# A change to a kernel

A Trainium2 kernel in raw Bass. Each change is traced through the code before it is run; then its result is given, and at the end why.

## The inputs

From the reference program:

~~~python
kernel_name = 'mk_decoder_postln_d1_seqx_r4_7f85cb'
~~~

The reference program's inputs, by name, type and shape:

~~~text
x: float32 [4, 512, 256]
ctx_1024: float32 [4, 1601, 256]
L0_attn_W_in: float32 [1024, 256]
L0_attn_conv_w: float32 [512, 1, 4]
L0_attn_conv_b: float32 [512]
L0_attn_W_x: float32 [48, 512]
L0_attn_W_dt: float32 [512, 16]
L0_attn_b_dt: float32 [512]
L0_attn_A_log: float32 [512, 16]
L0_attn_D: float32 [512]
L0_attn_W_out: float32 [256, 512]
L0_xattn_g1: float32 [256]
L0_xattn_b1: float32 [256]
L0_xattn_g2: float32 [256]
L0_xattn_b2: float32 [256]
L0_xattn_Wq: float32 [256, 1024]
L0_xattn_Wkv: float32 [256, 2048]
L0_xattn_Wout: float32 [1024, 256]
L0_ffn_router_w: float32 [8, 256]
L0_ffn_expert_bias: float32 [8]
L0_ffn_w1: float32 [8, 512, 256]
L0_ffn_w3: float32 [8, 512, 256]
L0_ffn_w2: float32 [8, 256, 512]
L0_ffn_sw1: float32 [2, 512, 256]
L0_ffn_sw3: float32 [2, 512, 256]
L0_ffn_sw2: float32 [2, 256, 512]
~~~

## The kernel

This version passes the check below. Parts that the changes do not touch are left out, as marked.

~~~python
from contextlib import ExitStack
import concourse.bass as bass
from concourse import mybir
F32 = mybir.dt.float32
F32R = mybir.dt.float32r
BF16 = mybir.dt.bfloat16
ALU = mybir.AluOpType
ACT = mybir.ActivationFunctionType
AX_X = mybir.AxisListType.X
P = 128
B, S, DM = 4, 512, 256
TT = S // P
KD = DM // P
EPS = 1e-5
DI, NS, DC, DTR = 512, 16, 4, 16
CT = DI // P
BATCHES = [B - 1] + list(range(B - 1))
KEPT = {}
def mamba(nc, *given):
# ... lines 20 to 26 stand in the diff
    for i in range(B):
        passing += [("t", i + 1, k) for k in range(KD)] if i + 1 < B else []
# ... lines 29 to 34 left out
    kept_bc = nc.dram_tensor("m_kept_bc", (B, NS, 2 * S), F32, kind="Internal").ap()
    KEPT.update(x=x, dtu=kept_dtu, y=kept_y, z=kept_z, bc=kept_bc, w_out_t=w_out_t)
    with ExitStack() as ctx:
        def sb(name, shape, dt=F32):
            return ctx.enter_context(nc.sbuf_tensor(name, shape, dt))
        def sem(name):
            return ctx.enter_context(nc.semaphore(name))
        ring = ctx.enter_context(nc.psum_tensor("m_ring", [P, 4, 512], F32))
# ... lines 43 to 62 left out
        x_loaded = sem("m_x_loaded")
        x_in_free = sem("m_x_in_free")
        consts_set = sem("m_consts_set")
# ... lines 66 to 71 left out
        dve_step = sem("m_dve_step")
# ... lines 73 to 82 left out
        bc_kept = sem("m_bc_kept")
# ... lines 84 to 91 left out
        var_ready = sem("m_var_ready")
# ... lines 93 to 97 left out
        def bank(what):
            return ring[:, place[what] % 4]
# ... lines 100 to 104 left out
        def _(sp):
# ... lines 106 to 114 left out
            for i in range(B + 1):
# ... lines 116 to 124 left out
                if i == 1:
                    for j, v in enumerate(gammas):
                        sp.dma_start(gb[:, j], v).then_inc(gammas_loaded, 16)
                    src = ctx_rows[BATCHES[0]]
                    sp.dma_start(rows[:, 0:CTX_T - 1], src[0:(CTX_T - 1) * P].rearrange("(t p) d -> p t d", p=P)
                                 ).then_inc(rows_loaded, 16)
                    sp.dma_start(rows[0:CL, CTX_T - 1], src[(CTX_T - 1) * P:LC]).then_inc(rows_loaded, 16)
                if b >= 0:
# ... lines 133 to 138 stand in the diff
                if 0 <= b < B - 1:
                    sp.wait_ge(dt_ready, b + 1)
# ... lines 141 to 143 left out
                if 0 <= b < B - 1:
                    sp.wait_ge(y0_ready, b + 1)
                    sp.dma_start(kept_y[b], y0[:].rearrange("p c s -> p (c s)")).then_inc(y0_kept, 16)
            sp.wait_ge(z_kept, 16 * (B - 1))
            sp.wait_ge(bc_kept, 32 * B)
            sp.wait_ge(y0_kept, 16 * (B - 1))
            sp.wait_ge(dt_kept, 16 * (B - 1))
# ... lines 151 to 156 stand in the diff
            nc.gpsimd.memset(wdt[:], 0.0).then_inc(consts_set, 1)
            nc.gpsimd.memset(ident[:], 0.0)
            nc.gpsimd.memset(xs_pad[:], 0.0).then_inc(consts_set, 1)
            pool.wait_ge(consts_set, 2)
# ... lines 161 to 239 left out
        def _(dve):
            dve.wait_ge(consts_set, 3)
            dve.wait_ge(w_loaded, 16 * 7)
            steps = [0]
            def step(ins):
                steps[0] += 1
                ins.then_inc(dve_step, 1)
                dve.wait_ge(dve_step, steps[0])
            def convolve(i, j):
                if j == 0 and i > 0:
                    dve.wait_ge(xs_ready, i * CT)
                for c in range(CT):
# ... lines 252 to 254 left out
                    if j == 0:
                        ins = nc.vector.tensor_scalar(cv[:, c], tap, w, None, ALU.mult)
                    else:
# ... lines 258 to 263 stand in the diff
                dve.wait_ge(xd_full, b + 1)
                if b > 0:
                    dve.wait_ge(bc_kept, 32 * b)
# ... lines 267 to 276 left out
            def finish_dt(b):
# ... lines 278 to 284 left out
                nc.vector.tensor_tensor(dt, ew[:], relu_dt[:], ALU.add).then_inc(dt_ready, 1)
                dve.wait_ge(dt_ready, b + 1)
# ... lines 287 to 298 stand in the diff
                    r = CL if t == CTX_T - 1 else P
                    ins = nc.vector.bn_aggr(mv[0:r, t], stats[0:r, t])
                step(ins)
                nc.vector.tensor_scalar(mv[:, 0:CTX_T, 1], mv[:, 0:CTX_T, 1], EPS, None, ALU.add).then_inc(var_ready, 1)
            dve.wait_ge(a_set, 1)
            step(nc.vector.tensor_scalar(a_neg[:], a_neg[:], -1.0, None, ALU.mult))
            for i in range(B + 1):
                b = i - 1
                if i < B:
# ... lines 308 to 315 stand in the diff
                    clip_dt(b)
                if i == B - 1:
# ... lines 318 to 328 left out
            def wait_bank(what):
                if place[what] >= 4:
                    pe.wait_ge(front_read, place[what] - 3)
# ... lines 332 to 379 left out
H, DH, LC = 16, 64, 1601
HG = 4
NH = B * H
NG = H // HG
GW = HG * DH
KV = LC + S
KVP = KV + KV % 2
KT = -(-KV // P)
KL = KV - (KT - 1) * P
CTX_T = -(-LC // P)
CL = LC - (CTX_T - 1) * P
KC = [(c, min(512, KVP - c)) for c in range(0, KVP, 512)]
KTAIL = KC[-1][1]
VB = [(2 * i, 2) for i in range(7)] + [(14, 1), (15, 1), (16, 1)]
NT = CTX_T + TT
PREP = [(2 * i, 2, P, 2 * i * P) for i in range(CTX_T // 2)] + [(CTX_T - 1, 1, CL, (CTX_T - 1) * P)]
# ... lines 396 to 399 left out
FX = 4
FS = 4
V_EARLY = 6
NX = TT * (len(KC) - 1) + 1
NU = CT * NS
U_STEP = 2.85
def beside(g):
    at = {kt: [] for kt in range(KT)}
# ... lines 408 to 417 left out
    if j % 2 == 1 and more:
        at[0].append(("Q", (g + 1) // 2, 0))
        for i in range(len(KC)):
            at[1 + i].append(("K", (g + 1) // 2, i))
    if j == HG - 1 and more:
        for i in range(V_EARLY):
            at[6 + 2 * i if i < 5 else 15].append(("V", (g + 1) // HG, i))
# ... lines 425 to 430 stand in the diff
        at[15].append(("G", b + 1, 0))
        for t in range(CTX_T):
            at[t].append(("S", b + 1, t))
# ... lines 434 to 452 left out
LAG_H, LAG_C = 2, 3
N_CTX = CTX_T // 2 + 1
# ... lines 455 to 461 stand in the diff
        early += [("V", 0, i - 1)] if 0 <= i - 1 < V_EARLY else []
        early += [("K", 0, i // 2 - 1)] if i in (2, 4, 6) else []
    steps = [[] for _ in range(NU + 16)]
    for u in range(NU):
        steps[u].append(("D", 0, u))
        steps[u + LAG_H].append(("H", 0, u))
# ... lines 468 to 496 stand in the diff
        def sb(name, shape, dt=F32):
            return ctx.enter_context(nc.sbuf_tensor(name, shape, dt))
        def sem(name):
            return ctx.enter_context(nc.semaphore(name))
        carry = sb("a_carry", [P, 2, CT, S])
        y = sb("a_y", [P, CT, S])
        bc_gate = sb("a_bc", [P, CT, S])
        shared = sb("a_shared", [P, CTX_T * DM + 2 * TT * DM])
        wt = sb("a_wt", [P, 6, KD, GW], F32R)
        rows = shared[:, 0:CTX_T * DM].rearrange("p (t d) -> p t d", d=DM)
        ident = sb("a_ident", [P, P])
        a_neg = sb("a_aneg", [P, CT, NS])
        gb = sb("a_gb", [P, 4, KD])
        stats = sb("a_stats", [P, NT, 6])
# ... lines 511 to 518 stand in the diff
        ring = ctx.enter_context(nc.psum_tensor("a_ring", [P, 2, 512], F32))
        kvh = sb("a_kvh", [P, KD, KVP], F32R)
        kvl = sb("a_kvl", [P, KD, KVP], F32R)
# ... lines 522 to 527 left out
        early = sb("a_early", [P, 6 * S + 2 * KVP + 32])
        vals = sb("a_vals", [P, KT * HG, DH + 1])
        o_sb = sb("a_osb", [P, 2, S])
        wo_sb = sb("a_wo", [P, 2, HG, DM + 1])
        lat = shared[:, CTX_T * DM:CTX_T * DM + TT * DM].rearrange("p (t d) -> p t d", d=DM)
        turned = shared[:, CTX_T * DM + TT * DM:].rearrange("p (i k n) -> p i k n", i=2, k=KD)
        bc = bc_gate[:].rearrange("p (i j) s -> p i j s", j=2)
        gate = bc_gate[:]
# ... lines 536 to 546 stand in the diff
        rinv = sb("a_rinv", [P, TT])
# ... lines 548 to 556 stand in the diff
        ring_full = sem("a_ring_full")
        ring_high = sem("a_ring_high")
        ring_free = [sem(f"a_ring_free{i}") for i in range(2)]
        turned_ready = sem("a_turned_ready")
        turned_high = sem("a_turned_high")
        turned_low = sem("a_turned_low")
# ... lines 563 to 572 left out
        var_ready = sem("a_var_ready")
        rstd_ready = sem("a_rstd_ready")
        rows_ready = sem("a_rows_ready")
        dve_step = sem("a_dve_step")
        x_loaded = sem("a_x_loaded")
        w_out_loaded = sem("a_w_out_loaded")
# ... lines 579 to 591 stand in the diff
        dbx_ready = sem("a_dbx_ready")
        scanned = sem("a_scanned")
        seen_ready = sem("a_seen_ready")
        y_added = sem("a_y_added")
        gated = sem("a_gated")
# ... lines 597 to 599 left out
        def of(g):
            return 0 if g % 2 == 0 else 1 + g // 2 % 2
# ... lines 602 to 613 stand in the diff
            return st[:, c % 2]
        def p_of(k):
            return carry[:, k // 2, 2 + k % 2]
        def x1_rows(b, t):
            return x1[:, BATCHES[b] * TT + t]
# ... lines 619 to 628 left out
        def wait_inputs_free(engine, b, u, r=2):
# ... lines 630 to 641 left out
        def _(sp):
            wo_src = wo.rearrange("(h p) d -> p h d", p=DH)
            def load_rows(b):
                sp.wait_ge(y_added, b * NU)
                src = ctx_rows[BATCHES[b]]
# ... lines 647 to 649 left out
            def load_wo(n):
                sp.dma_start(wo_sb[0:DH, n % 2, :, 0:DM], wo_src[:, n % NG * HG:(n % NG + 1) * HG]).then_inc(wo_loaded, 16)
            def load_first(m):
                pair, n = divmod(m, NS)
                if m >= 4:
                    wait_multiplied(sp, 0, 2 * (m - 4) + 1)
                sp.dma_start(bc_first[m % 4].rearrange("p i s -> p (i s)"),
                             KEPT["bc"][BATCHES[0], n].partition_broadcast(P)).then_inc(first_loaded[m % 4], 16)
# ... lines 658 to 670 left out
            def load_batch(b):
                sp.wait_ge(ring_full, AT["P", b - 1, TT - 1] + 1)
                sp.dma_start(y[:].rearrange("p c s -> p (c s)"), KEPT["y"][BATCHES[b]]).then_inc(y_loaded, 16)
                sp.wait_ge(turned_low, b * len(PREP))
                src = KEPT["dtu"][BATCHES[b]]
                for c in range(2):
# ... lines 677 to 694 stand in the diff
                if g > 1:
                    sp.wait_ge(st_full, (g - 1) * KT)
                own = slice(0, DH) if g % 2 == 0 else slice(DH, P)
                sp.dma_start(k_one[g % 2][0:DH, :].bitcast(F32), keys_of(g)[own, :].bitcast(F32)
                             ).then_inc(kone_loaded[g % 2], 16)
            def load_weights(n):
                sp.wait_ge(ring_full, AT["K", 2 * n - 1, len(KC) - 1] + 1)
                sp.dma_start(wt[:].rearrange("p i k n -> p (i k n)").bitcast(F32), w_dram[n % NG]).then_inc(w_loaded, 16)
                if n > 1:
# ... lines 704 to 709 stand in the diff
                    slot = h * KT + kt
                    if kt == (1 if g % 2 == 0 else 8) and g + 1 < NH:
# ... lines 712 to 725 left out
        def _(pool):
            nc.gpsimd.memset(kvh[:, :, KV:KVP].bitcast(F32), 0.0)
# ... lines 728 to 757 stand in the diff
                        nc.gpsimd.tensor_tensor(dbx_first[:, u % FX], dtu_of(0, c, 1), bc_first[u // 2 % 4][:, 0],
                                                ALU.mult).then_inc(dbx_pool, 1)
# ... lines 760 to 796 left out
            for g in range(NH):
                for kt in range(KT):
                    for what in BESIDE[g][kt]:
# ... lines 800 to 803 left out
                        elif what in POW:
                            make_rstd(what)
# ... lines 806 to 813 stand in the diff
                act.wait_ge(ring_full, AT[what] + 1)
                if c < N_CTX:
                    made = turned_first(what)
# ... lines 817 to 824 stand in the diff
                first = 0 if t < CTX_T else 2
                for k in range(KD):
                    a = nc.scalar.activation(turned[:, c % 2, k, 0:n * r], ring[:, bank(what), k * 2 * P:k * 2 * P + n * r],
                                             ACT.Identity, bias=gb[:, first + 1, k:k + 1], scale=gb[:, first, k:k + 1])
# ... lines 829 to 835 stand in the diff
                act.wait_ge(ring_full, AT[what] + 1)
                if kind == "Q":
                    if n == 0:
                        act.wait_ge(ring_full, AT["P", 0, TT - 1] + 1)
# ... lines 840 to 849 left out
                a.then_inc(ring_high, 1)
            def decays(b, u):
                if b == 0:
                    pair, n, c = first_unit(u)
# ... lines 854 to 862 stand in the diff
                if u == 0:
                    act.wait_ge(dtu_loaded, 48 * b)
                nc.scalar.activation(inputs(b, u)[0], dtu_of(b, c, 0), ACT.Exp,
                                     scale=a_neg[:, c, n:n + 1]).then_inc(decay_ready, 1)
            def turn_row(g):
                act.wait_ge(row_full, g + 1)
                nc.scalar.activation(qm[of(g)][DH:DH + 1, :], mx[0:1, 1, :], ACT.Copy, scale=-1.0).then_inc(row_done, 1)
            def make(what):
                if what in HIGH:
# ... lines 872 to 877 stand in the diff
                    decays(*what[1:])
# ... lines 879 to 898 left out
                        make(what)
# ... lines 900 to 910 stand in the diff
                dve.wait_ge(dve_step, steps[0])
# ... lines 912 to 927 left out
            def latent_sums(b):
# ... lines 929 to 931 left out
                for t in range(TT):
                    s = nc.vector.bn_aggr(mv[:, CTX_T + t], stats[:, CTX_T + t])
# ... lines 934 to 956 stand in the diff
                t, n, r, col = PREP[i]
                if i == 0 and b > 0:
                    dve.wait_ge(rstd_ready, POW["A", b, 1] + 1)
                if t == CTX_T:
                    dve.wait_ge(rstd_ready, POW["L", b, 0] + 1)
                for j in range(t, t + n):
                    if j < CTX_T:
                        src = dst = rows[0:r, j]
                    else:
                        src, dst = x1_rows(b, j - CTX_T), lat[:, j - CTX_T]
# ... lines 967 to 982 stand in the diff
                    dve.wait_ge(dbx_ready, late(b, u) + 1)
# ... lines 984 to 986 left out
                nc.vector.tensor_tensor_scan(state_of(b, u), dA, dB, 0.0, ALU.mult, ALU.add).then_inc(scanned, 1)
# ... lines 988 to 998 stand in the diff
                    dve.wait_ge(x_loaded, 16 * B)
                dve.wait_ge(ring_full, AT[what] + 1)
                nc.vector.tensor_tensor(x1_rows(b, t), x1_rows(b, t), ring[:, bank(what), 0:DM],
                                        ALU.add).then_inc(ring_free[bank(what)], 1)
            def low_rows(what):
                t, n, r, col = PREP[what[2]]
# ... lines 1005 to 1007 left out
                    o = nc.vector.tensor_tensor(kvl[:, :, col:col + n * r], turned_first(("T",) + what[1:]),
                                                kvh[:, :, col:col + n * r].bitcast(F32), ALU.subtract)
                    o.then_inc(turned_low, 1)
                    dve.wait_ge(turned_low, c + 1)
                    dve.sem_inc(ring_free[bank(("T",) + what[1:])], 1)
# ... lines 1013 to 1015 left out
            def low(what):
# ... lines 1017 to 1031 left out
                else:
                    t, w = VB[i]
                    r = tile_rows(t)
                    made = ring[0:r, k, 0:w * GW].rearrange("p (a d) -> p a d", d=DH)
# ... lines 1036 to 1051 left out
            def add_out(what):
# ... lines 1053 to 1056 left out
                row = x1_rows(g // H, t)
# ... lines 1058 to 1069 left out
            def norm_rows(b, what):
                dve.wait_ge(rstd_ready, POW[what] + 1)
                for t in range(TT):
                    s = nc.vector.tensor_scalar(x1_rows(b, t), x1_rows(b, t), end_mv[:, t, 0:1], end_rstd[:, t:t + 1],
                                                ALU.subtract, ALU.mult)
# ... lines 1075 to 1087 stand in the diff
                elif kind == "S":
                    row_stats(what)
                elif kind == "A":
# ... lines 1091 to 1119 left out
            for what in AFTER:
                make(what)
# ... lines 1122 to 1131 stand in the diff
                if b > 0:
                    pe.wait_ge(rows_ready, TT + (b - 1) * len(PREP) + i + 1)
                elif i >= N_CTX:
                    pe.wait_ge(rows_ready, t + n - CTX_T)
                wait_bank(what)
                for k in range(KD):
                    for j in range(n):
                        src = rows[0:r, t + j] if t < CTX_T else lat[:, t + j - CTX_T]
# ... lines 1140 to 1142 left out
            def product(out, lh, ll, rh, rl):
                terms = [(x, y, k) for x, y in ((lh, rh), (lh, rl), (ll, rh)) for k in range(KD)]
                for j, (x, y, k) in enumerate(terms):
                    mm = nc.tensor.matmul(out, x(k), y(k), start=(j == 0), stop=(j == len(terms) - 1))
                return mm
            def project(what):
                kind, n, i = what
                k0 = bank(what)
                if kind == "Q":
                    if n % (H // 2) == 0:
                        pe.wait_ge(turned_low, (n // (H // 2) + 1) * len(PREP))
                    if n > 0 and n % 2 == 0:
                        pe.wait_ge(w_loaded, 16 * (n // 2))
# ... lines 1156 to 1162 stand in the diff
                    c, w = KC[i]
                    mm = product(ring[:, k0, 0:w], *[lambda k, m=m: m[:, k, n % 2 * P:(n % 2 + 1) * P] for m in (wkh, wkl)],
                                 *[lambda k, m=m: m[:, k, c:c + w] for m in (kvh, kvl)])
                else:
                    t, w = VB[i]
                    r = tile_rows(t)
                    for j in range(w):
                        c = (t + j) * P
                        mm = product(ring[0:r, k0, j * GW:(j + 1) * GW],
# ... lines 1172 to 1177 stand in the diff
                elif i == 0:
                    wait_evicted(pe, ("Q", g // 2, 0))
                if i % TT == 0:
                    wait_evicted(pe, ("K", g // 2, i // TT))
# ... lines 1182 to 1215 left out
            def project_out(what):
# ... lines 1217 to 1222 left out
                nc.tensor.matmul(ring[:, bank(what), 0:DM + 1], o_sb[0:DH + 1, g % 2, t * P:(t + 1) * P],
                                 wo_sb[0:DH + 1, g // HG % 2, g % HG], start=True, stop=True).then_inc(ring_full, 1)
            def sum_state(u):
# ... lines 1226 to 1237 stand in the diff
                elif kind == "X":
                    row_scores(what[1], what[2])
                elif kind == "M":
# ... lines 1241 to 1245 left out
                elif kind == "T":
                    turn(what)
# ... lines 1248 to 1254 stand in the diff
                if s >= 2:
                    pe.wait_ge(exp_done, s - 1)
# ... lines 1257 to 1286 left out
E, NSH, TOPK, HID = 8, 2, 2, 512
MT = HID // P
NTILE = B * TT
SLOTS = B * S * TOPK // P + E - 1
# ... lines 1291 to 1293 left out
def experts(nc, router_t, expert_bias, w1_t, w3_t, w2_t, x2, out):
    x2_dram = nc.dram_tensor("e_x2_dram", (NTILE * P, DM), F32, kind="Internal").ap()
    y_dram = nc.dram_tensor("e_y_dram", (SLOTS * P, DM), F32, kind="Internal").ap()
    with ExitStack() as ctx:
        def sb(name, shape, dt=F32):
            return ctx.enter_context(nc.sbuf_tensor(name, shape, dt))
        def sem(name):
            return ctx.enter_context(nc.semaphore(name))
        ps_h = ctx.enter_context(nc.psum_tensor("e_h", [P, 2, 2, 512], F32))
        ps_o = ctx.enter_context(nc.psum_tensor("e_o", [P, TT, 512], F32))
# ... lines 1304 to 1310 left out
        gate = sb("e_gate", [P, 2, S])
        with nc.sbuf_tensor("e_gh", [P, MT, S], F32R) as gh, nc.sbuf_tensor("e_gl", [P, MT, S], F32R) as gl:
# ... lines 1313 to 1321 left out
        ident = sb("e_ident", [P, P])
# ... lines 1323 to 1340 left out
        index = sb("e_index", [P, SLOTS], U32)
        stats = sb("e_stats", [P, NTILE, 6])
        mv = sb("e_mv", [P, NTILE, 2])
        rstd = sb("e_rstd", [P, NTILE])
        half = sb("e_half", [P, TT])
# ... lines 1346 to 1350 left out
        before, ones, keep = [spare[:, 5376 + i * P:5376 + (i + 1) * P] for i in range(3)]
        early = spare[:, 5760:5760 + SLOTS * E].rearrange("p (j e) -> p j e", e=E)
        above = gate[:].rearrange("p r s -> p (r s)").rearrange("p (t e j) -> p t e j", e=E, j=E)
        small = [raw[:, i * P:(i + 1) * P] for i in range(8)]
        logits, rank = [s.rearrange("p (t e) -> p t e", e=E) for s in small[6:8]]
# ... lines 1356 to 1368 left out
        consts_set = sem("e_consts_set")
        first_loaded = [sem(f"e_first_loaded{j}") for j in range(3)]
# ... lines 1371 to 1380 left out
        dve_step = sem("e_dve_step")
# ... lines 1382 to 1406 left out
        var_ready = sem("e_var_ready")
        rstd_ready = sem("e_rstd_ready")
# ... lines 1409 to 1559 left out
            def step(ins):
                steps[0] += 1
                ins.then_inc(dve_step, 1)
                dve.wait_ge(dve_step, steps[0])
# ... lines 1564 to 1954 left out
def decoder(nc, t, out):
    with nc.sbuf_tensor("rows", [P, B * TT, DM], F32) as x:
# ... lines 1957 to 1972 left out
~~~

## The check

Each version is built for the chip and then run in the instruction-level simulator with its race detector on. The run must end, and the outputs must be finite and agree with the reference within bounds. A version can fail by a data race, a semaphore race, a deadlock, NaN or inf, wrong values, a read of memory that it has not written, or a refusal by the build. The simulator fills memory that was never written with NaN and refuses most reads of bytes that still belong to an earlier tile.

## Change 1, to the kernel above

~~~diff
--- before.py
+++ after.py
@@ -20,7 +20,7 @@
     KEPT["given"] = given
 def prepare(nc, ctx_rows, gammas, wq, wkv, w_dram, held):
     x, w_in_t, conv_w, conv_b, w_x_t, w_dt_t, b_dt, a_log, d_skip, w_out_t, x1 = KEPT["given"]
-    carry, y0, zs, rows, wt, ident, a_neg, gb, stats, mv, rstd, half = held
+    carry, y0, zs, rows, wt, ident, a_neg, gb, stats, mv, rstd, half, fetched = held
     dt, du = carry[:, 0], carry[:, 1]
     XD = DTR + 2 * NS
     passing = [("t", 0, k) for k in range(KD)] + [("x", 0, c) for c in range(CT)]
@@ -133,6 +133,11 @@
                     sp.wait_ge(xd_ready, b + 1)
                     sp.dma_start(kept_bc[b, :, 0:S], xdf[DTR:DTR + NS, :]).then_inc(bc_kept, 16)
                     sp.dma_start(kept_bc[b, :, S:2 * S], xdf[DTR + NS:DTR + 2 * NS, :]).then_inc(bc_kept, 16)
+                if b == B - 1:
+                    sp.wait_ge(bc_kept, 32 * B)
+                    for n, (place_of, loaded) in enumerate(fetched):
+                        sp.dma_start(place_of.rearrange("p i s -> p (i s)"), kept_bc[b, n].partition_broadcast(P)
+                                     ).then_inc(loaded, 16)
                 if i < B - 1:
                     wait_read(sp, ("z", i, CT - 1))
                     sp.dma_start(kept_z[i], zs[:].rearrange("p c s -> p (c s)")).then_inc(z_kept, 16)
@@ -151,6 +156,8 @@
             sp.wait_ge(du_kept, 16 * (B - 1))
             sp.wait_ge(gammas_loaded, 16 * 4)
             sp.wait_ge(w_stored, 16 * NG)
+            for place_of, loaded in fetched:
+                sp.wait_ge(loaded, 16)
         @block.gpsimd
         def _(pool):
             nc.gpsimd.memset(wx[:], 0.0)
@@ -258,6 +265,8 @@
                         ins = nc.vector.scalar_tensor_tensor(cv[:, c], tap, w, cv[:, c], ALU.mult, ALU.add)
                     if j == DC - 1:
                         ins.then_inc(conv_done, 1)
+                    if j == 0 and i == B - 1:
+                        context_stats(c)
                 if j < DC - 1:
                     step(ins)
             def keep_xd(b):
@@ -287,12 +296,11 @@
                 if b > 0:
                     dve.wait_ge(du_kept, 16 * b)
                 nc.vector.tensor_tensor(du, dt, xs[:, b % 2], ALU.mult).then_inc(du_ready, 1)
-            def context_stats():
+            def context_stats(c):
                 dve.wait_ge(rows_loaded, 32)
-                for t in range(CTX_T):
+                for t in range(c * CTX_T // CT, (c + 1) * CTX_T // CT):
                     r = CL if t == CTX_T - 1 else P
-                    ins = nc.vector.bn_stats(stats[0:r, t], rows[0:r, t])
-                step(ins)
+                    nc.vector.bn_stats(stats[0:r, t], rows[0:r, t])
             def context_sums():
                 dve.wait_ge(consts_set, 4)
                 for t in range(CTX_T):
@@ -308,8 +316,6 @@
                     convolve(i, 0)
                 if b >= 0:
                     keep_xd(b)
-                if i == B - 1:
-                    context_stats()
                 if i < B:
                     convolve(i, 1)
                 if b >= 0:
@@ -425,6 +431,9 @@
     if g > 0:
         for t in range(TT):
             at[6 + t].append(("O", g - 1, t))
+    else:
+        for t in range(TT):
+            at[4 + t].append(("j", 0, t))
     if following and h == 12:
         for t in range(TT):
             at[10 + t].append(("P", b + 1, t))
@@ -455,7 +464,9 @@
 def first_unit(u):
     pair, rest = divmod(u, 2 * NS)
     return pair, rest // 2, 2 * pair + rest % 2
-def first(after_high, after_out):
+BY_DVE = [u for u in range(NU) if u % 2 == 0 or u % 8 == 3]
+BY_POOL = [u for u in range(NU) if u not in BY_DVE]
+def first(engine):
     early = []
     for i in range(N_CTX + 1):
         early += [("T", 0, i)] if i < N_CTX else []
@@ -468,29 +479,50 @@
         steps[u + LAG_C].append(("C", 0, u))
     for q in range(2):
         steps[(q + 1) * 2 * NS + LAG_C].append(("Y", 0, q))
-    for i, what in enumerate(early):
-        at = i * (NU - 2) // len(early)
-        steps[at + (after_out if what[0] in "VK" else after_high if what[0] == "T" else 0)].append(what)
+    room = {"T": 13, "V": 10, "K": 13}
+    at, all_room = 0, sum(room[what[0]] for what in early)
+    for what in early:
+        step = at * (NU - 2) // all_room
+        at += room[what[0]]
+        later = {"PE": 0, "ACT": 1 if what[0] == "T" else 2, "DVE": 3}[engine]
+        steps[step + later].append(what)
         if what[0] == "T":
-            steps[at + after_out].append(("U",) + what[1:])
+            steps[step + later + (engine == "ACT")].append(("h",) + what[1:])
+            steps[step + later].append(("U",) + what[1:])
     made = [x for one in steps for x in one]
-    for t in range(TT + 2):
+    for t in range(TT + 1):
         made += [("P", 0, t), ("g", 0, t)] if t < TT else []
-        made += [("j", 0, t - 1), ("l", 0, t - 1)] if 0 <= t - 1 < TT else []
-        made += [("n", 0, t - 2)] if 0 <= t - 2 < TT else []
+        made += [("n", 0, t - 1)] if t > 0 else []
     for i in range(N_CTX, len(PREP)):
-        made += [("T", 0, i)] + ([("U", 0, i - 1)] if i > N_CTX else [])
-    made += [("U", 0, len(PREP) - 1), ("1", 0, 0), ("Q", 0, 0)]
+        made += [("T", 0, i), ("h", 0, i)] + ([("U", 0, i - 1), ("q", 0, i - 1)] if i > N_CTX else [])
+    made += [("U", 0, len(PREP) - 1), ("1", 0, 0)] + ([("Q", 0, 0)] if engine != "DVE" else [])
     for i in range(NX):
+        if engine == "DVE" and i in (8, 12):
+            made += [("K", 0, 1 + i // 4)]
         made += [("X", 0, i)]
-        made += [("K", 0, 3 + i // 4)] if i in (3, 7) else []
-    return made + [("M", 0, 0)]
-BEFORE, BEFORE_ACT, BEFORE_DVE = first(0, 0), first(1, 2), first(0, 3)
+        if engine != "DVE" and i in (3, 7):
+            made += [("K", 0, 3 + i // 4)]
+    return made + ([("Q", 0, 0)] if engine == "DVE" else []) + [("M", 0, 0)]
+BEFORE, BEFORE_ACT, BEFORE_DVE = first("PE"), first("ACT"), first("DVE")
 AFTER = [("O", NH - 1, t) for t in range(TT)] + [("E", B - 1, 0), ("F", B - 1, 0)]
 MADE = BEFORE + [x for g in range(NH) for kt in range(KT) for x in BESIDE[g][kt]] + AFTER
 AT = {x: i for i, x in enumerate(x for x in MADE if x[0] in "QKVOTP")}
+def ring_banks():
+    bank, rank, seen, others = {}, {}, [0, 0], 0
+    for what in AT:
+        if what not in BEFORE:
+            k = others % 2
+            others += 1
+        elif what[0] == "P":
+            k = 1 - what[2] % 2
+        else:
+            k = 1 if what[0] == "T" and what[2] >= N_CTX or what[0] == "K" and what[2] >= 3 else 0
+        bank[what], rank[what] = k, seen[k]
+        seen[k] += 1
+    return bank, rank
+BANK, RANK = ring_banks()
 HIGH = {x: i for i, x in enumerate(x for x in MADE if x[0] in "QK")}
-POW = {x: i for i, x in enumerate(x for x in MADE if x[0] in "EGLgl" or x[0] == "A" and x[2] == 1)}
+POW = {x: i for i, x in enumerate(x for x in MADE if x[0] in "EGLg" or x[0] == "A" and x[2] == 1)}
 def attention(nc, ctx_rows, g1, b1, g2, b2, wq, wkv, wo, x1):
     w_dram = nc.dram_tensor("a_w_split", (NG, P, 6 * KD * GW), F32, kind="Internal").ap()
     with ExitStack() as ctx:
@@ -511,8 +543,11 @@
         mv = sb("a_mv", [P, NT, 2])
         rstd = sb("a_rstd", [P, NT])
         half = sb("a_half", [P, NT])
+        halves = shared[:, CTX_T * DM:].rearrange("p (h i s) -> p h i s", h=2, i=2)
+        first_loaded = [sem(f"a_first_loaded{i}") for i in range(4)]
         prepare(nc, ctx_rows, (g1, b1, g2, b2), wq, wkv, w_dram,
-                (carry, y, bc_gate, rows, wt, ident, a_neg, gb, stats, mv, rstd, half))
+                (carry, y, bc_gate, rows, wt, ident, a_neg, gb, stats, mv, rstd, half,
+                 [(halves[:, i], first_loaded[i]) for i in range(2)]))
         st = ctx.enter_context(nc.psum_tensor("a_st", [P, 2, 512], F32))
         ps_o = ctx.enter_context(nc.psum_tensor("a_o", [P, 2, 512], F32))
         mx = ctx.enter_context(nc.psum_tensor("a_mx", [P, 2, 512], F32))
@@ -536,11 +571,10 @@
         parts = lambda t, at, n: t[:, at * S:(at + n) * S].rearrange("p (i s) -> p i s", s=S)
         decay, dbx, state, dtu_two = [parts(shared, 2 * i, 2) for i in range(3)] + [parts(shared, 6, 4)]
         w_out = shared[:, 8 * S:10 * S].rearrange("p (c d) -> p c d", d=DM)
-        dbx_first, state_first, bc_early = parts(early, 0, FX), parts(early, FX, FS), parts(early, FX + FS + 2, 4)
+        dbx_first, state_first, bc_early = parts(early, 0, FX), parts(early, FX, FS), parts(early, FX + FS + 2, 2)
         w_out_first = early[:, (FX + FS) * S:(FX + FS + 2) * S].rearrange("p (c d) -> p c d", d=DM)
-        bc_first = [bc_early[:, 0:2], bc_early[:, 2:4], o_sb[:],
-                    shared[:, CTX_T * DM:CTX_T * DM + 2 * S].rearrange("p (i s) -> p i s", s=S)]
-        decay_first, dtu_bank = [mx[:, 0], mx[:, 1], ps_o[:, 1]], ps_o[:, 0]
+        bc_first = [halves[:, 0], halves[:, 1], bc_early, o_sb[:]]
+        decay_first, dtu_bank = [mx[:, 0], mx[:, 1], ring[:, 1]], [ps_o[:, 0], ps_o[:, 1]]
         maxes = sb("a_maxes", [P, len(KC), TT])
         m_all = sb("a_mall", [P, TT], F32R)
         ident_r = sb("a_identr", [P, P], F32R)
@@ -548,9 +582,12 @@
         end_stats = sb("a_estats", [P, TT, 6])
         end_mv = sb("a_emv", [P, TT, 2])
         end_rstd = sb("a_erstd", [P, TT])
+        both_var = sb("a_bvar", [P, TT, 2])
+        both_rstd = sb("a_brstd", [P, TT, 2])
         wqh, wql, wkh, wkl, wvh, wvl = [wt[:, i] for i in range(6)]
         consts_set = sem("a_consts_set")
         ones_set = sem("a_ones_set")
+        wo_cleared = sem("a_wo_cleared")
         w_loaded = sem("a_w_loaded")
         wo_loaded = sem("a_wo_loaded")
         rows_loaded = sem("a_rows_loaded")
@@ -579,13 +616,11 @@
         y_loaded = sem("a_y_loaded")
         dtu_loaded = sem("a_dtu_loaded")
         bc_loaded = [sem(f"a_bc_loaded{i}") for i in range(2)]
-        first_loaded = [sem(f"a_first_loaded{i}") for i in range(4)]
         gate_loaded = sem("a_gate_loaded")
         dtu_turned = sem("a_dtu_turned")
         q_first = sem("a_q_first")
         dbx_dve = sem("a_dbx_dve")
         dbx_pool = sem("a_dbx_pool")
-        sums_out = sem("a_sums_out")
         seen_pool = sem("a_seen_pool")
         summed = sem("a_summed")
         decay_ready = sem("a_decay_ready")
@@ -602,12 +637,12 @@
         def tile_rows(kt):
             return KL if kt == KT - 1 else P
         def bank(what):
-            return AT[what] % 2
+            return BANK[what]
         def turned_first(what):
             t, n, r, col = PREP[what[2]]
             return ring[:, bank(what)].rearrange("p (k s) -> p k s", k=KD)[:, :, 0:n * r]
         def wait_evicted(engine, what):
-            engine.wait_ge(ring_free[bank(what)], AT[what] // 2 + 1)
+            engine.wait_ge(ring_free[bank(what)], RANK[what] + 1)
         def mx_bank(g, i):
             return (st if g == 0 and i % 4 >= 2 else mx)[:, i % 2]
         def sums(c):
@@ -677,18 +712,16 @@
                     sp.dma_start(carry[:, :, c], src[c].rearrange("p (i s) -> p i s", i=2)).then_inc(dtu_loaded, 16)
                 sp.dma_start(dtu_two.rearrange("p (c i) s -> p c (i s)", i=2), src[2:4].rearrange("c p n -> p c n")
                              ).then_inc(dtu_loaded, 16)
-            for m in range(4):
+            for m in range(2, 2 * NS):
                 load_first(m)
-            sp.dma_start(w_out_first, KEPT["w_out_t"].rearrange("(c p) d -> p c d", p=P)).then_inc(w_out_loaded, 16)
-            sp.wait_ge(ones_set, 1)
-            load_wo(0)
-            for b in range(B):
-                sp.dma_start(x1[:, BATCHES[b] * TT:(BATCHES[b] + 1) * TT],
-                             KEPT["x"][BATCHES[b]].rearrange("(t p) d -> p t d", p=P)).then_inc(x_loaded, 16)
-            for m in range(4, 2 * NS):
-                load_first(m)
+                if m == 6:
+                    sp.dma_start(w_out_first, KEPT["w_out_t"].rearrange("(c p) d -> p c d", p=P)).then_inc(w_out_loaded, 16)
+                if m in (8, 10, 12, 14):
+                    b = m // 2 - 4
+                    sp.dma_start(x1[:, BATCHES[b] * TT:(BATCHES[b] + 1) * TT],
+                                 KEPT["x"][BATCHES[b]].rearrange("(t p) d -> p t d", p=P)).then_inc(x_loaded, 16)
             def copy_keys(g):
-                wait_evicted(sp, ("K", g // 2, len(KC) - 1))
+                sp.wait_ge(ring_high, HIGH["K", g // 2, len(KC) - 1] + 1)
                 if g < 2:
                     sp.wait_ge(w_out_loaded, 16)
                     sp.wait_ge(ring_full, AT["P", 0, TT - 1] + 1)
@@ -704,6 +737,8 @@
                     sp.wait_ge(ring_full, AT["O", HG * (n - 1) - 1, TT - 1] + 1)
                 load_wo(n)
             copy_keys(0)
+            sp.wait_ge(ones_set, 2)
+            load_wo(0)
             for g in range(NH):
                 b, h = divmod(g, H)
                 for kt in range(KT):
@@ -728,30 +763,28 @@
             nc.gpsimd.memset(kvl[:, :, KV:KVP].bitcast(F32), 0.0)
             nc.gpsimd.memset(vals[:, :, DH:DH + 1], 1.0).then_inc(consts_set, 1)
             def set_ones():
-                pool.wait_ge(ring_full, AT["P", 0, TT - 1] + 1)
-                pool.wait_ge(rstd_ready, POW["l", 0, TT - 1] + 1)
+                pool.wait_ge(turned_low, len(PREP))
                 for i in range(2):
                     s = nc.gpsimd.memset(k_one[i][DH:DH + 1, :].bitcast(F32), 1.0)
                 s.then_inc(ones_set, 1)
-                pool.wait_ge(ones_set, 2)
+                nc.gpsimd.memset(wo_sb[DH:DH + 1], 0.0)
+                nc.gpsimd.memset(wo_sb[0:DH, :, :, DM:DM + 1], 0.0).then_inc(wo_cleared, 1)
+                pool.wait_ge(wo_cleared, 1)
+                nc.gpsimd.memset(wo_sb[DH:DH + 1, :, :, DM:DM + 1], 1.0).then_inc(ones_set, 1)
             def make_rstd(what):
                 pool.wait_ge(var_ready, POW[what] + 1)
                 if what[0] == "A":
                     nc.gpsimd.tensor_tensor(rstd[:, 0:CTX_T], mv[:, 0:CTX_T, 1], half[:, 0:CTX_T],
                                             ALU.pow).then_inc(rstd_ready, 1)
                 elif what[0] == "g":
-                    t = what[2]
-                    nc.gpsimd.tensor_tensor(end_rstd[:, t:t + 1], end_mv[:, t, 1:2], half[:, 0:1], ALU.pow).then_inc(rstd_ready, 1)
-                elif what[0] == "l":
-                    t = CTX_T + what[2]
-                    nc.gpsimd.tensor_tensor(rstd[:, t:t + 1], mv[:, t, 1:2], half[:, 0:1], ALU.pow).then_inc(rstd_ready, 1)
+                    nc.gpsimd.tensor_tensor(both_rstd[:, what[2]], both_var[:, what[2]], half[:, 0:2], ALU.pow).then_inc(rstd_ready, 1)
                 elif what[0] == "L":
                     nc.gpsimd.tensor_tensor(rstd[:, CTX_T:], mv[:, CTX_T:, 1], half[:, 0:TT], ALU.pow).then_inc(rstd_ready, 1)
                 else:
                     nc.gpsimd.tensor_tensor(end_rstd[:], end_mv[:, :, 1], half[:, 0:TT], ALU.pow).then_inc(rstd_ready, 1)
             def times_b(b, u):
                 if b == 0:
-                    if u % 2 == 1:
+                    if u in BY_POOL:
                         pair, n, c = first_unit(u)
                         wait_inputs_free(pool, 0, u, FX)
                         wait_first_loaded(pool, u)
@@ -806,8 +839,11 @@
             make_rstd(("E", B - 1, 0))
         @block.scalar
         def _(act):
-            nc.scalar.activation(ident_r[:], ident[:], ACT.Copy).then_inc(consts_set, 1)
-            nc.scalar.activation(dtu_bank, carry[:, 1, 0], ACT.Copy).then_inc(dtu_turned, 1)
+            def copy_dtu(c):
+                if c >= 2:
+                    act.wait_ge(dbx_dve, sum(first_unit(u)[2] == c - 2 or u < 2 * NS - 2 for u in BY_DVE if u < 2 * NS))
+                nc.scalar.activation(dtu_bank[c % 2], carry[:, 1, c], ACT.Copy).then_inc(dtu_turned, 1)
+            copy_dtu(0)
             def turn(what):
                 t, n, r, col = PREP[what[2]]
                 c = what[1] * len(PREP) + what[2]
@@ -817,8 +853,6 @@
                     for k in range(KD):
                         a = nc.scalar.activation(made[:, k], made[:, k], ACT.Identity, bias=gb[:, 1, k:k + 1], scale=gb[:, 0, k:k + 1])
                     a.then_inc(turned_ready, 1)
-                    act.wait_ge(turned_ready, c + 1)
-                    nc.scalar.activation(kvh[:, :, col:col + n * r], made, ACT.Copy).then_inc(turned_high, 1)
                     return
                 if c >= N_CTX + 2:
                     act.wait_ge(turned_low, c - 1)
@@ -829,7 +863,20 @@
                 a.then_inc(turned_ready, 1)
                 act.wait_ge(turned_ready, c + 1)
                 act.sem_inc(ring_free[bank(what)], 1)
-                nc.scalar.activation(kvh[:, :, col:col + n * r], turned[:, c % 2, :, 0:n * r], ACT.Copy).then_inc(turned_high, 1)
+                if what[1] > 0:
+                    turned_rows_high(what)
+            def turned_rows_high(what):
+                t, n, r, col = PREP[what[2]]
+                c = what[1] * len(PREP) + what[2]
+                act.wait_ge(turned_ready, c + 1)
+                src = turned_first(("T",) + what[1:]) if c < N_CTX else turned[:, c % 2, :, 0:n * r]
+                nc.scalar.activation(kvh[:, :, col:col + n * r], src, ACT.Copy).then_inc(turned_high, 1)
+            def values(what):
+                t, w = VB[what[2]]
+                act.wait_ge(ring_full, AT[what] + 1)
+                nc.scalar.activation(vals[:, t * HG:(t + w) * HG, 0:DH],
+                                     ring[:, bank(what), 0:w * GW].rearrange("p (a d) -> p a d", d=DH),
+                                     ACT.Copy).then_inc(ring_free[bank(what)], 1)
             def high(what):
                 kind, n, i = what
                 k = bank(what)
@@ -854,9 +901,13 @@
                     wait_inputs_free(act, 0, u, FD)
                     nc.scalar.activation(decay_first[u % FD], dtu_of(0, c, 0), ACT.Exp,
                                          scale=a_neg[:, c, n:n + 1]).then_inc(decay_ready, 1)
+                    if u == 1:
+                        copy_dtu(1)
+                    if u == 2:
+                        nc.scalar.activation(ident_r[:], ident[:], ACT.Copy).then_inc(consts_set, 1)
                     if u == 2 * NS - 1:
-                        act.wait_ge(dbx_dve, NS)
-                        nc.scalar.activation(dtu_bank, carry[:, 1, 2], ACT.Copy).then_inc(dtu_turned, 1)
+                        copy_dtu(2)
+                        copy_dtu(3)
                     return
                 n, c = divmod(u, CT)
                 wait_inputs_free(act, b, u)
@@ -872,6 +923,10 @@
                     high(what)
                 elif what[0] == "T":
                     turn(what)
+                elif what[0] == "h":
+                    turned_rows_high(what)
+                elif what[0] == "V" and what in BEFORE:
+                    values(what)
                 elif what[0] == "M":
                     turn_row(what[1])
                 elif what[0] == "D":
@@ -900,11 +955,7 @@
             copy_o(NH - 1)
         @block.vector
         def _(dve):
-            nc.vector.memset(wo_sb[DH:DH + 1], 0.0)
-            nc.vector.memset(wo_sb[0:DH, :, :, DM:DM + 1], 0.0).then_inc(dve_step, 1)
-            dve.wait_ge(dve_step, 1)
-            nc.vector.memset(wo_sb[DH:DH + 1, :, :, DM:DM + 1], 1.0).then_inc(ones_set, 1)
-            steps = [1]
+            steps = [0]
             def step(ins):
                 steps[0] += 1
                 ins.then_inc(dve_step, 1)
@@ -934,23 +985,21 @@
                 step(s)
                 nc.vector.tensor_scalar(mv[:, CTX_T:, 1], mv[:, CTX_T:, 1], EPS, None, ALU.add).then_inc(var_ready, 1)
             def tile_var(what):
-                kind, b, t = what
-                src = x1_rows(b, t)
-                to_stats, to_mv = (end_stats[:, t], end_mv[:, t]) if kind == "g" else (stats[:, CTX_T + t], mv[:, CTX_T + t])
-                if kind == "g":
-                    wait_evicted(dve, ("P", b, t))
-                step(nc.vector.bn_stats(to_stats, src))
-                step(nc.vector.bn_aggr(to_mv, to_stats))
-                nc.vector.tensor_scalar(to_mv[:, 1:2], to_mv[:, 1:2], EPS, None, ALU.add).then_inc(var_ready, 1)
+                b, t = what[1:]
+                wait_evicted(dve, ("P", b, t))
+                step(nc.vector.bn_stats(end_stats[:, t], x1_rows(b, t)))
+                step(nc.vector.bn_aggr(end_mv[:, t], end_stats[:, t]))
+                nc.vector.tensor_scalar(both_var[:, t, 0:1], end_mv[:, t, 1:2], EPS, None, ALU.add)
+                nc.vector.tensor_scalar(both_var[:, t, 1:2], end_mv[:, t, 1:2], 1.0 + EPS, EPS * EPS, ALU.mult,
+                                        ALU.add).then_inc(var_ready, 1)
             def tile_normal(what):
                 kind, b, t = what
                 row = x1_rows(b, t)
                 if kind == "j":
+                    step(nc.vector.tensor_scalar(row, row, end_mv[:, t, 0:1], both_rstd[:, t, 0:1], ALU.subtract, ALU.mult))
+                else:
                     dve.wait_ge(rstd_ready, POW["g", b, t] + 1)
-                    step(nc.vector.tensor_scalar(row, row, end_mv[:, t, 0:1], end_rstd[:, t:t + 1], ALU.subtract, ALU.mult))
-                else:
-                    dve.wait_ge(rstd_ready, POW["l", b, t] + 1)
-                    nc.vector.tensor_scalar(lat[:, t], row, mv[:, CTX_T + t, 0:1], rstd[:, CTX_T + t:CTX_T + t + 1],
+                    nc.vector.tensor_scalar(lat[:, t], row, end_mv[:, t, 0:1], both_rstd[:, t, 1:2],
                                             ALU.subtract, ALU.mult).then_inc(rows_ready, 1)
             def normalised(what):
                 b, i = what[1:]
@@ -967,16 +1016,20 @@
                     s = nc.vector.tensor_scalar(dst, src, mv[0:r, j, 0:1], rstd[0:r, j:j + 1], ALU.subtract, ALU.mult)
                 s.then_inc(rows_ready, 1)
             def times_b_first(u):
-                if u % 2 == 0:
-                    dve.wait_ge(dtu_turned, u // (2 * NS) + 1)
+                if u in BY_DVE:
+                    pair, n, c = first_unit(u)
+                    dve.wait_ge(dtu_turned, c + 1)
                     wait_first_loaded(dve, u)
                     wait_inputs_free(dve, 0, u, FX)
-                    nc.vector.tensor_tensor(dbx_first[:, u % FX], dtu_bank, bc_first[u // 2 % 4][:, 0],
+                    nc.vector.tensor_tensor(dbx_first[:, u % FX], dtu_bank[c % 2], bc_first[u // 2 % 4][:, 0],
                                             ALU.mult).then_inc(dbx_dve, 1)
             def scan(b, u):
                 dve.wait_ge(decay_ready, unit(b, u) + 1)
                 if b == 0:
-                    dve.wait_ge(dbx_dve if u % 2 == 0 else dbx_pool, u // 2 + 1)
+                    if u in BY_DVE:
+                        dve.wait_ge(dbx_dve, BY_DVE.index(u) + 1)
+                    else:
+                        dve.wait_ge(dbx_pool, BY_POOL.index(u) + 1)
                     if u >= FS:
                         dve.wait_ge(summed, u - FS + 1)
                 else:
@@ -988,11 +1041,7 @@
             def gate_first(q):
                 dve.wait_ge(summed, (q + 1) * 2 * NS)
                 for c in (2 * q, 2 * q + 1):
-                    s = nc.vector.tensor_tensor(y[:, c], sums(c), y[:, c], ALU.add)
-                s.then_inc(sums_out, 1)
-                dve.wait_ge(sums_out, q + 1)
-                for c in (2 * q, 2 * q + 1):
-                    nc.vector.tensor_tensor(y[:, c], y[:, c], gate[:, c], ALU.mult).then_inc(gated, 1)
+                    nc.vector.tensor_tensor(y[:, c], sums(c), gate[:, c], ALU.mult).then_inc(gated, 1)
             def add_mamba(what):
                 b, t = what[1:]
                 if t == 0:
@@ -1075,13 +1124,15 @@
                 step(s)
             def make(what):
                 kind = what[0]
+                if kind == "V" and what in BEFORE:
+                    return
                 if kind in "QKV":
                     low(what)
                 elif kind == "X":
                     row_max(what[1], what[2])
                 elif kind == "O":
                     add_out(what)
-                elif kind in "gl":
+                elif kind == "g":
                     tile_var(what)
                 elif kind in "jn":
                     tile_normal(what)
@@ -1122,10 +1173,9 @@
         @block.tensor
         def _(pe):
             pe.wait_ge(consts_set, 2)
-            pe.wait_ge(ones_set, 1)
             def wait_bank(what):
-                if AT[what] >= 2:
-                    pe.wait_ge(ring_free[bank(what)], AT[what] // 2)
+                if RANK[what] >= 1:
+                    pe.wait_ge(ring_free[bank(what)], RANK[what])
             def turn(what):
                 b, i = what[1:]
                 t, n, r, col = PREP[i]
@@ -1156,7 +1206,9 @@
                 elif n == 0 and what in BEFORE:
                     pe.wait_ge(turned_low, i + 1 if kind == "V" else 2 * i + 2 if i < 3 else len(PREP))
                 wait_bank(what)
-                if kind == "Q":
+                if kind == "Q" and n == 0:
+                    mm = queries(len(PREP) - 1)
+                elif kind == "Q":
                     mm = product(ring[:, k0], *[lambda k, w=w: w[:, k, n % 2 * P:(n % 2 + 1) * P] for w in (wqh, wql)],
                                  *[lambda k, w=w: w[:, k, LC:KV] for w in (kvh, kvl)])
                 elif kind == "K":
@@ -1172,6 +1224,14 @@
                                      *[lambda k, m=m: m[:, k, c:c + r] for m in (kvh, kvl)],
                                      *[lambda k, m=m: m[:, k] for m in (wvh, wvl)])
                 mm.then_inc(ring_full, 1)
+            def queries(i):
+                t, n, r, col = PREP[i]
+                pe.wait_ge(turned_low, i + 1)
+                if i == N_CTX:
+                    wait_bank(("Q", 0, 0))
+                return product(ring[:, bank(("Q", 0, 0)), col - LC:col - LC + n * r],
+                               *[lambda k, w=w: w[:, k, 0:P] for w in (wqh, wql)],
+                               *[lambda k, w=w: w[:, k, col:col + n * r] for w in (kvh, kvl)])
             def row_scores(g, i):
                 if i == 0 and g == 0:
                     pe.wait_ge(q_first, 1)
@@ -1226,12 +1286,16 @@
                 wait_multiplied(pe, 0, u)
                 pair, n, c = first_unit(u)
                 if u == 2 * NS:
-                    pe.wait_ge(sums_out, 1)
-                nc.tensor.matmul(sums(c), ident[:], state_first[:, u % FS], start=(n == 0), stop=(n == NS - 1)).then_inc(summed, 1)
+                    pe.wait_ge(gated, 2)
+                if n == 0:
+                    nc.tensor.matmul(sums(c), ident[:], y[:, c], start=True, stop=False)
+                nc.tensor.matmul(sums(c), ident[:], state_first[:, u % FS], start=False, stop=(n == NS - 1)).then_inc(summed, 1)
             def make(what):
                 kind = what[0]
                 if kind in "QKV":
                     project(what)
+                elif kind == "q":
+                    queries(what[2])
                 elif kind == "C":
                     if what[1] == 0:
                         sum_state(what[2])
@@ -1248,7 +1312,8 @@
             def scores(g, kt):
                 s, r = g * KT + kt, tile_rows(kt)
                 if s == 0:
-                    pe.wait_ge(ones_set, 2)
+                    pe.wait_ge(ones_set, 1)
+                    wait_evicted(pe, ("Q", 0, 0))
                 if kt == 0:
                     pe.wait_ge(row_done, g + 1)
                     pe.wait_ge(kone_loaded[g % 2], 16 * (g // 2 + 1))
~~~

### Trace

1. The diff, hunk by hunk.
 - `prepare` takes `fetched`: two slots of `halves` plus `first_loaded[0..1]`. SP fills them at b == 3 and waits for them at the end.
 - `context_stats(c)` is spread over `convolve(B-1, 0)`, and its `step` goes.
 - New "j" entries sit beside head 0. `first(engine)` has new spacing, with "h", "q" and `BY_DVE`/`BY_POOL`. `BANK`/`RANK` replace `AT % 2`.
 - `bc_first` order changes. `decay_first[2]` becomes `ring[:, 1]`, and `dtu_bank` becomes two `ps_o` banks. `both_var` and `both_rstd` are added, and `sums_out` goes.
 - SP load order changes, `copy_keys` waits on `ring_high`, and `load_wo(0)` moves.
 - `set_ones` also fills `wo_sb`, which DVE did before.
 - ACT: `ident_r` moves from the block's start into `decays` at u == 2. `copy_dtu`, `turned_rows_high` and `values` are new.
 - DVE: combined variance, the new split of B products, and `gate_first` without the y add.
 - PE: the `ones_set` start wait goes. `queries` is split, y is added through `ident`, and `scores` waits change.

2. Prefetch. CTX_T = 13, so `shared` has 3328 + 2048 columns and `halves` is exactly the last 2048, disjoint from `rows`. SP waits `bc_kept` at 32*4 = 128, the sum of all eight stores, so both stores of b = 3 have landed before the broadcast reads. KEPT's BATCHES[0] is 3 and m = 0, 1 give n = 0, 1, so the contents match. SP ends `prepare` only after 16 on each sem, and `load_first` starts at m = 2. Nothing is left open here.

3. `context_stats(c)`: ranges for c = 0..3 are 0-3, 3-6, 6-9 and 9-13, all 13 tiles. `step(ins)` increments on the convolve instruction, which precedes the last statistics. Could `context_sums` read stale `stats`? `convolve(i, 1)` comes between with later stepped instructions on the same queue. The Trainium skill gives VectorE as strict FIFO, so a waited later instruction follows them. Closed.

4. `copy_dtu`. `BY_DVE` below 32 holds 16 even units and 3, 11, 19, 27: 20 in all. c = 2 waits 20. For c = 3 the sum drops only u = 30, giving 19; the last c == 1 reader, 27, is the 18th increment. DVE waits `dtu_turned >= c + 1`, so u = 3 (c = 1) waits 2, which is given after D1. The counts agree.

5. Banks in `BEFORE`: early T, V and K0..2 use ring bank 0 while `decay_first[2]` uses bank 1. P0 is the first ring user of bank 1 and follows the gating of all units. The separation holds on the printed lines.

6. Now the moved `ident_r`. Its line was the first ACT instruction:
 `nc.scalar.activation(ident_r[:], ident[:], ACT.Copy).then_inc(consts_set, 1)`.
 It is now under `if u == 2:` inside `decays`. The other printed increment of the attention `consts_set` is on Pool's `memset(vals[:, :, DH:DH + 1], 1.0)`. PE opens with `pe.wait_ge(consts_set, 2)` before any matmul. So PE needs both increments, and ACT supplies its own only after the decay of unit 2. Does ACT reach that without PE?

7. `first("ACT")` by hand. The u loop appends first: steps[0] = [D0], steps[1] = [D1], steps[2] = [H0, D2]. `early[0]` is ("T", 0, 0), since i = 0 is below N_CTX = 7. For it, at = 0, so step = 0 * 62 // all_room = 0. `later` is 1 for a T on ACT. T0 is therefore appended to steps[1], behind D1, and "h" goes to steps[2] behind D2. Flattened: D0, D1, T0, U0, H0, D2, h0, ...

8. ACT walks that list. D0 and D1 write `decay_first[0]` and `[1]`; u == 1 also runs `copy_dtu(1)`. Then `turn(("T", 0, 0))` executes `act.wait_ge(ring_full, AT[what] + 1)`. T0 is the first member of `AT`, so this is `ring_full >= 1`. D2, and with it `ident_r`, stands behind this wait in the same queue.

9. Who raises `ring_full` to 1? Only PE's matmul work does, the first being its transpose for T0. PE stands at `consts_set >= 2`. Pool's memset gives 1, and the second increment is the one behind ACT's wait. ACT waits for PE's T0 and PE waits for ACT's D2: a cycle. Before the change, `ident_r` came ahead of everything on ACT, so the same placement of T0 in steps[1] was harmless.

10. Can something else close it? Pool's initial memsets and DVE's start are printed and add no further `consts_set` increment. The removed DVE prelude used `ones_set`, another semaphore. ACT's dispatch loop is partly left out, but the list `BEFORE_ACT` is built in the order above, and `make` sends T to `turn` and D to `decays`. TensorE may pull LDWEIGHTS ahead, but that does not pass a sequencer wait, and its matmuls stay in program order. No printed line breaks the cycle.

11. Remaining places, briefly. `set_ones` waits `turned_low` at len(PREP), which implies P is finished, so the `early` aliases are dead. `wo_sb` row 64 is set after `wo_cleared`, and `load_wo(0)` follows `ones_set >= 2`. `gate_first` precedes the reuse of the sums through `gated >= 2`. `both_rstd[:, t, 1]` comes from var*(1+EPS)+EPS², which is (var+EPS) times the second normalisation's own var plus EPS: v/(v+e)+e = (v+ev+e²)/(v+e). The algebra is right.

12. Forecast: the cycle of steps 6-9 is met at the start of the attention block on every schedule, ahead of any possible value or race fault. DVE stops soon after for lack of T0's high part, and the run cannot end. What remains uncertain is the left-out lines, the ACT loop among them. A deadlock is expected.

Verdict before the run: it deadlocks (chance of passing: 8 in 100).

### Result

The version deadlocked.

~~~text
DeadlockException: Deadlock detected!
simulate(): machine quiescent with 53 timeline(s) still parked — deadlock:
  core 0 I-1316: parked on SemWait { wait: SyncWait { sync_type: semaphore, id: 184, ant_name: Some("a_scanned"), wait_mode: sem_ge_imm, wait_value: Some(3), wait_reg: None }, receive_overhead_ns: 8 }
  core 0 I-13924: parked on SemWait { wait: SyncWait { sync_type: semaphore, id: 141, ant_name: Some("a_consts_set"), wait_mode: sem_ge_imm, wait_value: Some(2), wait_reg: None }, receive_overhead_ns: 29 }
  core 0 I-2851: parked on SemWait { wait: SyncWait { sync_type: semaphore, id: 147, ant_name: Some("a_ring_full"), wait_mode: sem_ge_imm, wait_value: Some(1), wait_reg: None }, receive_overhead_ns: 8 }
~~~

## Trying a fix

Steps 6 to 9 found this fault: `a_consts_set` at 2 is PE's opening wait, `a_ring_full` at 1 is ACT's wait for T0, and `a_scanned` at 3 needs unit 2's decay. The `ident_r` copy must precede T0, so it belongs under `u == 1`.

~~~diff
--- before.py
+++ after.py
@@ -904,5 +904,4 @@
                     if u == 1:
                         copy_dtu(1)
-                    if u == 2:
                         nc.scalar.activation(ident_r[:], ident[:], ACT.Copy).then_inc(consts_set, 1)
                     if u == 2 * NS - 1:
~~~

The copy now follows D1 and `copy_dtu(1)`, neither of which needs PE, and stands before T0 in `steps[1]`. PE therefore gets its second `consts_set` increment and can raise `ring_full`. No count or space changes, and the copy stays among the decays. The remaining risk is a fault in the reordered ring banks, the ACT evictions or the left-out lines that the early stop hid. A pass is likely. Chance of passing: 84 in 100.

The patched version passed the check.

The pass confirms that the copy under `u == 1` breaks the cycle and that no second fault showed in the simulator (the patched version was not run on a chip). The patch cures the fault and adds no wait. It gives up only the copy's place after D2; the copy stays among the decays. That D1 needs nothing from PE rests partly on the left-out body of `wait_inputs_free`. No other printed place shows the slip.

## Why change 1 failed

An engine's stream cannot pass its own unmet wait, so an increment that another engine waits for has to stand ahead of every wait that needs, directly or through other engines, what that engine does only after the increment. The code fixes that order; the Trainium skill's page on debugging hangs names unsatisfiable waits as a cause of kernel hangs. Before the change the copy came first on ACT, ahead of every wait there. A chip would hang too (not run).

The trace in hindsight. Step 7 decided it, by flattening the ACT list; steps 8 and 9 closed the cycle. The recounts hold: 20 `BY_DVE` units below 32, unit 27 the 18th, 13 tiles, 128 for `bc_kept`, N_CTX = 7. The result settles step 10's doubt about the left-out ACT loop, since a wait on `ring_full` for 1 did park. Step 5's gating before P0 and step 12's account of where DVE stops rest partly on left-out lines. Step 12 is wrong that the cycle is met ahead of any possible value or race fault: the changed lines of `prepare`, and the units that start before T0, run earlier and could have shown one. The trace did not foresee the `a_scanned` wait. It fits D2 being stuck and also DVE stopping for lack of T0's high part, as step 12 says, because `first("DVE")` puts `("U", 0, 0)` in `steps[3]`, ahead of the third scan. The pass of the patched version supports the remaining checks of steps 2 to 5 and 11 in the simulator only.

To carry over. When an instruction that raises a semaphore is moved later on its engine, write out that engine's instructions in order, flattening any scheduled list, and check that no wait ahead of the new place needs, directly or through other engines, work that the semaphore holds back.
